# A change to a kernel

A Trainium2 kernel in raw Bass. Each change is traced through the code before it is run; then its result is given, and at the end why.

## The inputs

The reference program's inputs, by name, type and shape:

~~~text
x: float32 [12500, 64]
src: int32 [212500]
dst: int32 [212500]
edge_attr_64: float32 [212500, 64]
edge_weight1: float32 [212500, 1]
L0_gnn_conv1_Wl: float32 [64, 64]
L0_gnn_conv1_bl: float32 [64]
L0_gnn_conv1_Wr: float32 [64, 64]
L0_gnn_mlp_W1: float32 [64, 64]
L0_gnn_mlp_b1: float32 [64]
L0_gnn_mlp_W2: float32 [64, 64]
L0_gnn_mlp_b2: float32 [64]
L0_gnn_conv2_Wl: float32 [64, 64]
L0_gnn_conv2_bl: float32 [64]
L0_gnn_conv2_Wr: float32 [64, 64]
L1_gnn_u: float32 [16, 64]
L1_gnn_W1: float32 [128, 64]
L1_gnn_b1: float32 [64]
L1_gnn_g1: float32 [64]
L1_gnn_be1: float32 [64]
L1_gnn_W2: float32 [128, 64]
L1_gnn_b2: float32 [64]
L1_gnn_g2: float32 [64]
L1_gnn_be2: float32 [64]
L2_gnn_weight: float32 [64, 64]
L2_gnn_h_bias: float32 [64]
L3_gnn_W: float32 [64, 64]
L3_gnn_b: float32 [64]
~~~

## The kernel

This version passes the check below. Parts that the changes do not touch are left out, as marked.

~~~python
import concourse.bass as bass
from concourse import mybir
from contextlib import ExitStack
P = 128
N = 12500
E = 212500
H = 64
NT = -(-N // P)
NP = NT * P
C = 13
GROUPS = -(-E // (P * C))
ITERS = GROUPS // 2
# ... lines 13 to 15 left out
TB = 7
NB = NT // TB
BN = TB * P
# ... lines 19 to 34 left out
EARLY = NB - 1
# ... lines 36 to 38 left out
PART_SCALE = 4096.0
TOP = 16384.0
ROOT_E = 462
COUNT_UNIT = 2.0 ** -9
assert GROUPS == P and NB * TB == NT and NB % 2 == 0 and COARSE * FINE * SPAN == P * FC
W_CONV1, W_MLP1, W_MLP2, W_CONV2, W_L1X, W_L1E, W_L1Z, W_L2, W_L3 = 0, 1, 2, 4, 5, 6, 7, 8, 9
C_BL1, C_B1, C_B2, C_BZ, C_G2, C_BE2 = range(6)
R_B2, R_BL2, R_B1, R_HB, R_B3, R_G1, R_BE1 = range(7)
def gnn_program(nc, x_rows, x_feat, src_idx, dst_idx, src_flat, dst_flat, att, edge_feat, consts, valid, weights,
# ... lines 48 to 50 left out
    ALU, ACT, AX = mybir.AluOpType, mybir.ActivationFunctionType, mybir.AxisListType
    V, S, T = nc.vector, nc.scalar, nc.tensor
    ctx = ExitStack()
    with ctx:
        def sb(name, shape, dt=f32):
            return ctx.enter_context(nc.sbuf_tensor(name, shape, dt))
        def sem(name):
            return ctx.enter_context(nc.semaphore(name))
        def sems(name, n=2):
            return [sem(f"{name}{i}") for i in range(n)]
# ... lines 61 to 82 left out
        ident, iota0 = cst[:, 0, :], cst[:, 1, :]
# ... lines 84 to 86 left out
        ones = sb("ones", [P, P])
        wts = sb("wts", [P, weights.shape[1], H])
# ... lines 89 to 97 left out
        dinv = sb("dinv", [P, NT])
# ... lines 99 to 101 left out
        stats = sb("stats", [H, 2 * NB, 6])
        sta = area[:, 0:2 * BN].rearrange("p (s n) -> p s n", s=2)
        stb = area[:, 2 * BN:4 * BN].rearrange("p (s n) -> p s n", s=2)
        nod = area[:, 4 * BN:4 * BN + 6 * TB * H].rearrange("p (s a t f) -> p s a t f", s=2, a=3, f=H)
        ln = sb("ln", [P, 2, 3, TB])
        eft = sta
# ... lines 108 to 152 left out
        scale = sb("scale", [P, 2, 2])
        chk = sb("chk", [P, 4])
        ok_i = sb("ok_i", [1, 1], i32)
        ident_h = sb("ident_h", [P, 2, P], f16)
# ... lines 157 to 162 stand in the diff
        scaled_in = [emsg[:, 0, :, :], emsg[:, 1, :, :], accum[:, 0, :, :], accum[:, 1, :, :]]
        values_in = [t[:, h, 0:C * H].rearrange("p (c f) -> p c f", f=H) for t in (stb, sta) for h in range(2)]
        def onehots_of(t, kind=f8):
            return t.bitcast(kind).rearrange("p (c w) -> p c w", w=W)
# ... lines 167 to 169 left out
        block_rows = sta[:, 0, :].bitcast(f16).rearrange("p (u t a f) -> p u t a f", u=2, t=TB, a=2)
        FEW = 10
        sums_a, sums_b = wide[:, NT * H:NT * H + FEW * TB * H], area[:, 2 * BN:2 * BN + (NB - FEW) * TB * H]
        need = sb("need", [1, EARLY, EACH])
        reach = sb("reach", [1, GROUPS - BEFORE])
        chk_n = sb("chk_n", [1, 2])
        banks = ctx.enter_context(nc.psum_tensor("banks", [P, 8, 512], f32))
        bank = [banks[:, i, :] for i in range(8)]
# ... lines 178 to 185 left out
        s_dst, s_par, s_att, s_xf, s_deg = sem("dst_in"), sem("params_in"), sem("att_in"), sem("xfeat_in"), sem("deg_moved")
        s_set = sem("constants_set")
        s_pair = sem("edge_weights_in")
        s_lim = sem("setup_steps")
        s_win = sem("windows_known")
        s_gate = sem("gate")
        s_pre = sem("pass_prepared")
        s_shift = s_norm = sem("windows_shifted_or_weights_centred")
        s_pass = sem("pass_done")
        s_table = sem("table_stored")
        s_weighed = sem("onehots_placed")
        def hold(eng, s, value):
            eng.wait_ge(s, value)
            eng.sem_inc(s_gate, 1)
        class Pass:
            def __init__(self, name, gathers=True, sums=True):
# ... lines 202 to 205 left out
                self.onehot = sem(f"{name}_onehot")
                self.summed = sem(f"{name}_summed")
                self.added = sem(f"{name}_added")
# ... lines 209 to 213 left out
        s_emm = sem("edge_product")
        s_eh = sem("edge_act")
        s_esq = sem("edge_squared")
        s_eacc = sems("edge_accumulated")
        s_est = sems("edge_stored")
        s_hl, s_mul = sems("act_loaded", RING), sem("act_scaled")
        s_mad, s_msg = sem("act_shifted"), sem("message")
        s_oh, s_hi, s_lo = sems("message_onehots_moved", RING), sem("message_high"), sem("message_low")
        s_fold = sem("residual_steps")
        s_mean, s_zmean = sem("mean_steps"), sem("z_means")
        b_half, b_heads, b_res = sem("b_x_halves_in"), sem("b_lists_in"), sem("b_rows_in")
        b_find, b_fine, b_tab = sem("b_search_steps"), sem("b_fine_heads_in"), sem("b_fine_table")
        b_raw = sems("b_spans_in")
        b_pre, b_turn, b_ready = sem("b_fields"), sem("b_turned"), sem("b_fields_by_edge")
        b_oh, b_mm, b_ev = sem("b_onehot_steps"), sem("b_products"), sem("b_counts")
        b_st = sems("b_stored")
        b_sum, b_kept = sem("b_conv1_sums"), sem("b_conv1_kept")
        x_mm, x_ev, x_top, y_top = sem("x_products"), sem("x_kept"), sem("x_scale_steps"), sem("y_scale_steps")
        s_ok_in, s_ok = sem("counts_check_steps"), sem("counts_checked")
        h_in = [sems(f"h_slot{u}_half_in") for u in range(2)]
# ... lines 234 to 239 stand in the diff
        class Turns:
            def __init__(self, name, steps, stores=True, of=None):
                self.steps = steps
                self.turn = sems(f"{name}_turn") if of is None else of.turn
                if stores:
                    self.stored = sems(f"{name}_stored") if of is None else of.stored
            def wait(self, eng, i, h, step):
                eng.wait_ge(self.turn[h], i * self.steps + step)
                if eng is nc.scalar or eng is nc.gpsimd:
                    eng.sem_inc(s_gate, 1)
        def done(ins, d, h):
            ins.then_inc(d.turn[h], 1)
        d_conv1, d_z, d_l1, d_l2 = (Turns("d_conv1", 7), Turns("d_z", 3, stores=False), Turns("d_l1", 15),
                                    Turns("d_l2", 13))
        d_norm = Turns("d_norm", 11, of=d_l1)
        d_mlp, d_dense = Turns("d_mlp", 11, stores=False), Turns("d_dense", 20)
        d_conv2 = Turns("d_conv2", 18, of=d_dense)
        DENSE_PERIOD = 120
# ... lines 258 to 265 stand in the diff
            eng.wait_ge(s_win, 1)
            return eng.value_load(span_i[0:1, 0:1], min_val=0, max_val=NP) // W + 1
        def group(t, g):
            return t[bass.ds(g, 1), :, :].rearrange("a p c -> (a p) c")
        def load_lists(sp, n_win, used, edge=False):
# ... lines 271 to 281 left out
        def gather(pool, p, n_win, windows, table, used, before, to=gath):
# ... lines 283 to 312 left out
        def add_windows(dve, p, n_win, before, width=H, weigh=False, scale=None):
# ... lines 314 to 373 left out
        def by_tile(t, b):
            return t[:, bass.ds(b * TB, TB)].rearrange("p (t o) -> p t o", o=1).to_broadcast([P, TB, H])
# ... lines 376 to 379 left out
        def nb(h, j):
            return bank[4 * h + j]
        def nodes(h, j):
            return nb(h, j)[:, 0:TB * H].rearrange("p (t f) -> p t f", t=TB)
        def halves(t, h, lo, hi):
            return [t[lo:hi, h, j * HB:(j + 1) * HB] for j in range(2)]
        def turns(eng, d, steps, place=lambda step: step, period=None, written_out=False):
            period = period or d.steps
            lag = period // 2
            even = [(place(step), 0, 0, step, work) for step, work in steps]
            odd = [(place(step) + lag, 1, 0, step, work) for step, work in steps if place(step) + lag <= period]
            late = [(place(step) + lag - period, 1, 1, step, work) for step, work in steps if place(step) + lag > period]
            def run(i, parts):
                for _, h, back, step, work in sorted(parts, key=lambda part: part[:2]):
                    d.wait(eng, i - back, h, step)
                    ins = work(2 * (i - back) + h, h)
                    if ins is None:
                        eng.sem_inc(d.turn[h], 1)
                    else:
                        done(ins, d, h)
            run(0, even + odd)
            if written_out:
                for i in range(1, DITERS):
                    run(i, even + odd + late)
            else:
                with eng.Fori(1, DITERS) as i:
                    run(i, even + odd + late)
            run(DITERS, late)
        def open_turns(pe, d):
            for h in range(2):
                pe.sem_inc(d.turn[h], 1)
# ... lines 411 to 428 left out
        def node_by_feat(src):
            def work(b, h):
                for t in range(TB):
                    j, at = divmod(t, 4)
                    last = T.matmul(nb(h, 1 + j)[H:P, at * P:(at + 1) * P], nod[:, h, src, t, :], ident,
                                    start=True, stop=True)
                return last
            return work
        def take_feat(b, h):
            S.copy(sta[H:P, h, 0:4 * P], nb(h, 1)[H:P, 0:4 * P])
            return S.copy(sta[H:P, h, 4 * P:BN], nb(h, 2)[H:P, 0:3 * P])
        def times_w(w):
            def work(b, h):
                for t in range(TB):
                    last = T.matmul(nb(h, 3)[:, t * H:(t + 1) * H], sta[H:P, h, t * P:(t + 1) * P], wts[H:P, w, :],
                                    start=True, stop=True)
                return last
            return work
        def sums_to_sta(b, h):
# ... lines 448 to 461 left out
        def ln_scale(to):
            def work(b, h):
                return V.tensor_tensor(nod[:, h, to, :, :], nod[:, h, 1, :, :], over_features(ln[:, h, 1, :]),
                                       ALU.mult)
            return work
        def keep_resid(b, h):
            return S.copy(tiles(resid, b), nod[:, h, 1, :, :])
        def ln_dve(first):
            return [(first, ln_sum), (first + 1, ln_center), (first + 3, ln_var), (first + 5, ln_rstd)]
        def ln_act(first):
            return [(first + 2, ln_square), (first + 4, ln_std)]
        def add_resid(b, h, j=0):
            return V.tensor_tensor(nod[:, h, 1, :, :], nodes(h, j), tiles(resid, b), ALU.add)
# ... lines 475 to 492 left out
        def scale_dve(dve, w, src, s):
            V.tensor_reduce(top[:, w:w + 1], src, AX.XY, ALU.max, apply_absolute_value=True).then_inc(s, 1)
            dve.wait_ge(s, 2)
            V.tensor_reduce(scale[0:1, w, 0:1], bank[7][0:1, 0:P], AX.X, ALU.max).then_inc(s, 1)
# ... lines 497 to 499 left out
            V.reciprocal(scale[0:1, w, 0:1], scale[0:1, w, 1:2]).then_inc(s, 1)
            dve.wait_ge(s, 6)
            V.tensor_copy(scale[:, w, :], bank[7][:, P:P + 2]).then_inc(s, 1)
        def scale_pe(pe, w, s):
            pe.wait_ge(s, 1)
            T.matmul(bank[7][0:1, 0:P], top[:, w:w + 1], ident, start=True, stop=True).then_inc(s, 1)
            pe.wait_ge(s, 5)
            T.matmul(bank[7][:, P:P + 2], ones[0:1, :], scale[0:1, w, :], start=True, stop=True).then_inc(s, 1)
# ... lines 508 to 534 left out
        def coarse_dve(dve):
# ... lines 536 to 549 left out
            V.tensor_reduce(found[:, 0, :], head_cmp, AX.X, ALU.add).then_inc(b_find, 1)
# ... lines 551 to 554 left out
        def fine_dve(dve):
# ... lines 556 to 560 left out
            V.tensor_reduce(found[:, 1, :], fine_cmp, AX.X, ALU.add).then_inc(b_find, 1)
# ... lines 562 to 568 left out
        def fields_dve(dve, b, u, nth):
# ... lines 570 to 585 left out
            V.tensor_reduce(caught[:, bass.ds(b, 1)], r_v, AX.X, ALU.add).then_inc(b_pre, 1)
# ... lines 587 to 612 left out
        def build_pe(pe):
            def turn(b):
# ... lines 615 to 670 left out
        def counts_in(sp, k, each=None):
# ... lines 672 to 687 left out
        def product(pe, k, i, t, to, of, end):
            u, n = t % 2, ND_PAIR // 2 * (DITERS * k + i) + t // 2
            for half in range(2):
                hold(pe, h_in[u][half], 16 * (n + 1))
                for s in range(half * NT // 2, (half + 1) * NT // 2):
                    last = T.matmul(to, tile_in[u].bitcast(f8)[:, s * P:(s + 1) * P],
                                    of[:, s, :, :].rearrange("p a f -> p (a f)"),
                                    start=(s == 0 and end), stop=(s == NT - 1))
                last.then_inc(h_mm[k], 1)
        def times_counts(pe, k, src):
            for i in range(DITERS):
                for t in range(2 * TB):
                    hold(pe, h_red[k - 1], 2 * TB * i + t + 1)
                    to = bank[t % 2][:, 0:2 * H]
                    T.matmul(to, ident_h[:, 1, :], parts[src][:, 2 * TB * i + t, :, :].rearrange("p a f -> p (a f)"),
                             start=True, stop=False)
                    product(pe, k, i, t, to, parts[src], False)
            pe.wait_ge(h_mm[k], 2 * ND_PAIR * DITERS + 4)
            pe.sem_inc(h_mm[k + 1], 4)
        def hop_dve(dve, k, to):
            dve.sem_inc(h_red[k - 1], 2)
            def tile(i, t):
                u, at, b = t % 2, bass.ds(2 * TB * i + t, 1), 4 * (2 * TB * i + t)
                hold(dve, h_mm[k], 2 * (ND_PAIR * i + t) + 6)
                V.tensor_reduce(nod[:, u, 0, 0, :], bank[u][:, 0:2 * H].rearrange("p (a f) -> p f a", a=2),
                                AX.X, ALU.add).then_inc(h_dve[k - 1], 1)
                hold(dve, h_dve[k - 1], b + 1)
                dve.sem_inc(h_red[k - 1], 1)
                V.tensor_scalar(nod[:, u, 1, 0, :], nod[:, u, 0, 0, :], dinv2[:, at], 1.0 / COUNT_UNIT,
                                ALU.mult, ALU.mult).then_inc(h_dve[k - 1], 1)
                hold(dve, h_dve[k - 1], b + 2)
                def part(a):
                    return parts[to][:, at, a, :].rearrange("p t f -> p (t f)")
                V.tensor_copy(part(0), nod[:, u, 1, 0, :]).then_inc(h_dve[k - 1], 1)
                hold(dve, h_dve[k - 1], b + 3)
                V.tensor_tensor(part(1), nod[:, u, 1, 0, :], part(0), ALU.subtract).then_inc(h_dve[k - 1], 1)
            with dve.Fori(0, DITERS) as i:
                for t in range(2 * TB):
# ... lines 726 to 732 stand in the diff
                work(b, 1).then_inc(l_turn, 1)
        def part_load(act, b, j):
            n = NB * b + j
# ... lines 736 to 738 left out
        def high_of_block(k):
            return lambda b, h: V.tensor_copy(block_rows[:, k % 2, :, 0, :], nod[:, h, 0, :, :])
        def low_of_block(k):
            return lambda b, h: V.tensor_tensor(block_rows[:, k % 2, :, 1, :], nod[:, h, 0, :, :],
                                                block_rows[:, k % 2, :, 0, :], ALU.subtract)
        def keep_block(k):
            return lambda b, h: S.copy(parts[0][:, bass.ds(b * TB, TB), :, :], block_rows[:, k % 2, :, :, :])
        def early_act(act, b, k, groups):
# ... lines 747 to 753 stand in the diff
                if k == EARLY:
                    act.wait_ge(f_sc, j + 1)
                    S.copy(tiles(parts_of(1, 0), j), nod[:, j % 2, 0, :, :]).then_inc(f_hi, 1)
        def part_product(pe, b, k, j, last_block=False):
# ... lines 758 to 764 stand in the diff
                    T.matmul(to, ident_h[:, 1, :], parts[0][:, j * TB + t, :, :].rearrange("p a f -> p (a f)"),
                             start=True, stop=False)
                for s in range(TB):
                    last = T.matmul(to, part_in[u].bitcast(f8)[:, t, s * P:(s + 1) * P],
                                    block_rows[:, k % 2, s, :, :].rearrange("p a f -> p (a f)"),
                                    start=(s == 0 and not last_block), stop=(s == TB - 1))
            last.then_inc(c_mm, 1)
        def att_group(pe, q, k, h):
            hold(pe, p_att.added, q + 1)
            hold(pe, p_att.onehot, q + 1)
            pe.wait_ge(p_att.rows_in[h], 16 * C * (k + 1))
# ... lines 776 to 791 stand in the diff
            with pe.Fori(0, EARLY // 2) as i:
                for s in range(2 * EACH):
                    att_group(pe, BEFORE + 2 * EACH * i + s, BEFORE // 2 + EACH * i + s // 2, s % 2)
                    step(2 * i + s // EACH, s // EACH, s % EACH)
            for s in range(EACH - 1):
                q = BEFORE + EACH * (EARLY - 1) + s
                att_group(pe, q, q // 2, q % 2)
                step(EARLY - 1, EARLY - 1, s)
            pe.wait_ge(p_att.summed, GROUPS + RING)
            pe.sem_inc(h_mm[1], 1)
            step(EARLY, EARLY, 0)
            for j in range(NB):
                part_product(pe, EARLY, EARLY, j, last_block=True)
                if j == NB - 2:
                    pe.wait_ge(c_mm, NB * EARLY + j + 3)
# ... lines 807 to 812 stand in the diff
            dve.sem_inc(p_att.added, 2)
            dve.sem_inc(c_ev, 3)
            def place(q, h):
# ... lines 816 to 835 left out
            def part_added(b, j):
                n, u = NB * b + j, j % 2
                hold(dve, c_mm, n + 3)
                hold(dve, c_ev, 2 * n + 3)
                V.tensor_tensor(hop_sums(j), hop_sums(j), hi_lo(u, 1)[:, :, 0, :], ALU.add).then_inc(c_ev, 1)
                hold(dve, c_ev, 2 * n + 4)
# ... lines 842 to 851 stand in the diff
            V.memset(sums_b, 0.0).then_inc(s_pre, 1)
            dve.wait_ge(s_pre, 9)
            with dve.Fori(0, BEFORE // 2) as i:
# ... lines 855 to 857 left out
            with dve.Fori(0, EARLY // 2) as i:
# ... lines 859 to 863 left out
            for s in range(EACH - 1):
                q = BEFORE + EACH * (EARLY - 1) + s
# ... lines 866 to 868 left out
                step(EARLY - 1, EARLY - 1, s)
            step(EARLY, EARLY, 0)
# ... lines 871 to 874 left out
            for j in range(NB):
                part_added(EARLY, j)
                dve.wait_ge(c_ev, 2 * (NB * EARLY + j) + 5)
                if j >= 2:
                    dve.wait_ge(f_lo, j - 1)
                V.scalar_tensor_tensor(nod[:, j % 2, 0, :, :], hop_sums(j), 1.0 / COUNT_UNIT, by_tile(dinv2, j), ALU.mult,
# ... lines 881 to 883 left out
            to_parts(NB - 1)
# ... lines 885 to 890 left out
        def edges_to_sums_sp(sp, n_win, early=False):
# ... lines 892 to 925 left out
        def _(sp):
# ... lines 927 to 934 left out
            for t, src in ((wts[:, :, :], weights), (col[:, :], cols), (row[:, :, :], rows), (val[:, :], valid)):
# ... lines 936 to 948 left out
            with sp.If(ok > 0):
# ... lines 950 to 953 left out
                def store_last(i, h):
                    hold(sp, d_dense.turn[h], i * d_dense.steps + 1)
# ... lines 956 to 964 left out
                back_to_rows(sp)
                edges_to_sums_sp(sp, n_win, early=True)
                counts_in(sp, 1)
# ... lines 968 to 974 stand in the diff
                for h in range(2):
                    store_out(DITERS, h)
                for h in range(2):
                    sp.wait_ge(d_out.stored[h], 16 * DITERS + 16)
# ... lines 979 to 997 left out
        def edges_to_sums_pool(pool, n_win, tables, before, early=False):
# ... lines 999 to 1001 left out
            def scaled(s, k, q):
                hold(pool, s_hl[s], 16 * (k + 1))
                hold(pool, s_msg, q + 1)
                pool.tensor_tensor(scaled_in[s], values_in[s], bn[:, 1:2, :].to_broadcast([P, C, H]), ALU.mult)\
                    .then_inc(s_mul, 1)
            pool.sem_inc(s_mul, RING if early else 2)
            if early:
                with pool.Fori(0, ITERS // 2) as j:
                    for s in range(RING):
                        scaled(s, j, RING * j + s)
            else:
                with pool.Fori(0, n_win) as w:
                    with pool.Fori(0, ITERS) as i:
                        for h in range(2):
                            scaled(h, w * ITERS + i, 2 * (w * ITERS + i) + h)
# ... lines 1017 to 1022 left out
        def _(pool):
            pool.iota(thr[:, :], pattern=[[P * D, BATCHES]], base=0, channel_multiplier=D,
                      allow_small_or_imprecise_dtypes=True).then_inc(s_set, 1)
            pool.memset(ones[:, :], 1.0).then_inc(s_set, 1)
# ... lines 1027 to 1031 left out
            pool.iota(need[:, :, :], pattern=[[BN, EARLY], [0, EACH]], base=BN, channel_multiplier=0,
# ... lines 1033 to 1050 left out
        def _(act):
# ... lines 1052 to 1063 left out
            S.activation(dinv[:, :], dinv2[:, :], ACT.Sqrt).then_inc(s_dg, 1)
# ... lines 1065 to 1101 left out
            def z_silu(b, h):
                return S.activation(sta[0:H, h, :], blk(feat, 0, H, b), ACT.Silu, scale=bnz[:, 2:3], bias=bnz[:, 3:4])
# ... lines 1104 to 1107 left out
            def edges_to_sums_act(n_win, early=False):
# ... lines 1109 to 1147 left out
                turns(act, d_z, [(2, z_to_feat)])
# ... lines 1149 to 1151 left out
                if early:
                    turns(act, d_norm, [(1, silu_in_place), (5, ln_square), (7, ln_std)])
                else:
                    turns(act, d_l1, [(1, z_silu), *ln_act(4), (11, keep_resid), (13, take_feat)])
            n_win = n_windows(act)
            ok = counts_hold(act)
            with act.If(ok > 0):
                turns(act, d_dense, [*ln_act(7), (14, keep_resid), (16, take_feat), (17, sta_to_root)],
                      DENSE_AT.get, DENSE_PERIOD)
                edges_to_sums_act(n_win, early=True)
                with act.Fori(0, EARLY // 2) as i:
                    for k in range(2):
# ... lines 1164 to 1170 stand in the diff
                S.activation(dinv[:, :], dinv2[:, :], ACT.Sqrt).then_inc(s_dg, 1)
                act.wait_ge(s_pass, 2)
                turns(act, d_conv2, [(1, root_to_sta), *ln_act(5), (12, keep_resid), (14, take_feat),
                                     (15, sta_to_root)])
                edges_to_sums_act(n_win)
                act.wait_ge(s_pass, 4)
                turns(act, d_l2, [(1, sums_to_sta), *ln_act(4), (11, keep_resid), (13, keep_hop)])
                for k in range(2):
                    act.wait_ge(s_pass, 5 + k)
                    turns(act, d_hop[k], [(1, sums_to_sta), (5, keep_hop)])
                act.wait_ge(s_pass, 7)
                turns(act, d_hop[2], [(1, sums_to_sta), (6, take_feat), *ln_act(10)])
        @block.tensor
        def _(pe):
            pe.wait_ge(s_set, 6)
            pe.wait_ge(b_find, 3)
            T.matmul(bank[4][:, 0:COARSE], ones[0:COARSE, :], iota_w[0:COARSE, 0, 0:COARSE], start=True, stop=True)\
                .then_inc(b_find, 1)
            pe.wait_ge(s_lim, 3)
            T.matmul(bank[0][:, 0:P], diag[:, :], ident, start=True, stop=True)
            T.matmul(bank[1][:, 0:P], base_f[:, :], ident, start=True, stop=True).then_inc(s_lim, 1)
            pe.wait_ge(s_lim, 8)
            pe.wait_ge(s_set, 6)
            T.matmul(bank[2][:, 0:P], ones[:, :], diag[:, :], start=True, stop=True)
            T.matmul(bank[3][0:1, 0:P], lim[:, 2:3], ident, start=True, stop=True).then_inc(s_lim, 1)
# ... lines 1196 to 1199 left out
            for g in range(NB):
                half, at = divmod(g, NB // 2)
# ... lines 1202 to 1211 left out
            T.matmul(bank[7][0:NT, 0:P], rmean[:, :], ident, start=True, stop=True).then_inc(s_dg, 2)
            pe.wait_ge(s_ok_in, 3)
            T.matmul(bank[6][:, 0:3], ones[:, :], chk[:, 0:3], start=True, stop=True)
            T.matmul(bank[6][0:1, P:2 * P], chk[:, 1:2], ident, start=True, stop=True).then_inc(s_ok_in, 1)
            def mlp_by_feat(b, h):
                for t in range(TB):
                    last = T.matmul(nb(h, t // 4)[0:H, (t % 4) * P:(t % 4 + 1) * P], nod[:, h, 0, t, :], ident,
                                    start=True, stop=True)
                return last
            def mlp_layer(w, to, src):
                def work(b, h):
                    pe.sem_inc(s_gate, 1)
                    for j in range(2):
                        last = T.matmul(nb(h, to + j)[0:H, 0:HB], wts[0:H, w, :], halves(src, h, 0, H)[j],
# ... lines 1226 to 1228 left out
            def mlp_by_node(b, h):
                for t in range(TB):
                    last = T.matmul(nb(h, 2 + t // 4)[:, (t % 4) * P:(t % 4 + 1) * P], sta[0:H, h, t * P:(t + 1) * P],
                                    wxy[0:H, 2:4, :].rearrange("p a f -> p (a f)"), start=True, stop=True)
                return last
            open_turns(pe, d_mlp)
            turns(pe, d_mlp, [(3, mlp_by_feat), (5, mlp_layer(W_MLP1, 2, sta)), (7, mlp_layer(W_MLP2, 0, stb)),
                              (9, mlp_by_node)])
            scale_pe(pe, 1, y_top)
            def conv1(b, h):
                hold(pe, s_mean, 6 * ((b - h) // 2) + 5 + h)
                for j in range(2):
                    last = T.matmul(nb(h, j)[0:H, 0:HB], wts[:, W_CONV1, :], blk(feat, 0, P, b, j),
                                    start=True, stop=True)
                return last
            def mlp1(b, h):
                pe.sem_inc(s_gate, 1)
                for j in range(2):
                    last = T.matmul(nb(h, 2 + j)[0:H, 0:HB], wts[0:H, W_MLP1, :], halves(sta, h, 0, H)[j],
                                    start=True, stop=True)
                return last
            def mlp2(b, h):
                for t in range(TB):
                    T.matmul(nb(h, 2)[:, t * H:(t + 1) * H], stb[0:H, h, t * P:(t + 1) * P], wts[0:H, W_MLP2, :],
                             start=True, stop=True)
                for j in range(2):
                    last = T.matmul(nb(h, j)[:, 0:HB], wts[0:H, W_MLP2:W_MLP2 + 2, :].rearrange("p a f -> p (a f)"),
                                    halves(stb, h, 0, H)[j], start=True, stop=True)
                return last
            def conv2(b, h):
                for t in range(TB):
                    last = T.matmul(nb(h, 0)[:, t * H:(t + 1) * H], sta[:, h, t * P:(t + 1) * P], wts[:, W_CONV2, :],
                                    start=True, stop=True)
                return last
            def dense(k, of, first, last):
                def work(b, h):
                    for t in range(first, last):
                        to = nb(h, t // 4)[:, (t % 4) * P:(t % 4 + 1) * P]
                        if k > 0:
                            T.matmul(to, ident_h[:, 1, :],
                                     of[:, bass.ds(TB * b + t, 1), :, :].rearrange("p t a f -> p (t a f)"),
                                     start=True, stop=False)
                        product(pe, k, (b - h) // 2, TB * h + t, to, of, k == 0)
                return work
            def zlin(b, h):
                hold(pe, s_zmean, b + 1)
                for j in range(2):
                    last = T.matmul(nb(h, j)[0:H, 0:HB], wts[:, W_L1Z, :], blk(feat, 0, P, b, j), start=True, stop=True)
                return last
            def rows_and_product(b, h):
                for t in range(TB):
                    last = T.matmul(nb(h, t // 4)[:, (t % 4) * P:(t % 4 + 1) * P], feat[:, b * BN + t * P:b * BN + (t + 1) * P],
                                    w_norm[:, :, :].rearrange("p a f -> p (a f)"), start=True, stop=True)
                return last
            def edges_to_sums_pe(early=False):
                def add_up(n, src, first, last):
                    for lo, hi in ((0, CA), (CA, C)):
                        ins = T.matmul(bank[n][:, 0:(hi - lo) * H], ones[:, :],
                                       src[:, lo:hi, :].rearrange("p c f -> p (c f)"),
                                       start=first and lo == 0, stop=last and hi == C)
                    return ins
# ... lines 1290 to 1295 stand in the diff
                add_up(4, accum[:, 0, :, :], True, False)
                add_up(5, accum[:, 0, :, :], True, False)
                with pe.Fori(0, ITERS) as i:
# ... lines 1299 to 1331 left out
                open_turns(pe, d_z)
                turns(pe, d_z, [(1, zlin)])
                open_turns(pe, d_l1)
                if early:
                    pe.wait_ge(s_norm, 6)
                    for b in range(NB):
                        d_norm.wait(pe, b // 2, b % 2, 2)
                        done(rows_and_product(b, b % 2), d_norm, b % 2)
                else:
                    turns(pe, d_l1, [(2, feat_by_node), (11, node_by_feat(1)), (14, times_w(W_L2))])
# ... lines 1342 to 1346 left out
            with pe.If(ok > 0):
                pe.wait_ge(y_top, 10)
                pe.sem_inc(h_mm[0], 4)
                open_turns(pe, d_dense)
                turns(pe, d_dense, [(1, dense(0, rows2, 0, 3)), (2, dense(0, rows2, 3, 5)),
                                    (3, dense(0, rows2, 5, TB)), (14, node_by_feat(1)),
                                    (17, times_w(W_L1X))], DENSE_AT.get, DENSE_PERIOD, written_out=True)
# ... lines 1354 to 1362 stand in the diff
                open_turns(pe, d_conv1)
                pe.wait_ge(s_xf, 16)
                turns(pe, d_conv1, [(1, conv1), (3, mlp1), (5, mlp2)])
                pe.wait_ge(s_deg, 64)
                pe.wait_ge(d_conv1.turn[0], DITERS * d_conv1.steps + 1)
                T.matmul(bank[2][:, 0:NT], diag[0:NT, :], ident[0:NT, 0:NT], start=True, stop=True).then_inc(s_dg, 1)
                sum_groups(pe, p_conv2, n_win, lambda h, c: gath[:, h, c, 0:H], gathered(p_conv2))
                open_turns(pe, d_conv2)
                turns(pe, d_conv2, [(3, conv2), (12, node_by_feat(1)), (15, times_w(W_L1X))])
                edges_to_sums_pe()
                open_turns(pe, d_l2)
                turns(pe, d_l2, [(2, feat_by_node)])
                for k in range(3):
                    sum_groups(pe, p_hop[k], n_win, lambda h, c: gath[:, h, c, 0:H], gathered(p_hop[k]))
                    open_turns(pe, d_hop[k])
                    turns(pe, d_hop[k], [(2, feat_by_node)]
                          + ([(5, node_by_feat(1)), (7, times_w(W_L3))] if k == 2 else []))
        @block.vector
        def _(dve):
# ... lines 1382 to 1386 left out
            V.tensor_reduce(diag[:, :], dst_f[:, :, :], AX.X, ALU.min).then_inc(s_lim, 1)
            V.tensor_reduce(base_f[:, :], dst_f[:, :, :], AX.X, ALU.max).then_inc(s_lim, 1)
            dve.wait_ge(s_lim, 4)
            V.tensor_reduce(lim[:, 0:1], bank[0][:, 0:P], AX.X, ALU.min).then_inc(s_lim, 1)
            V.tensor_reduce(lim[:, 1:2], bank[1][:, 0:P], AX.X, ALU.max).then_inc(s_lim, 1)
            dve.wait_ge(s_lim, 6)
            V.tensor_tensor(lim[:, 2:3], lim[:, 1:2], lim[:, 0:1], ALU.subtract).then_inc(s_lim, 1)
            V.tensor_scalar(diag[:, :], ident, lim[:, 0:1], None, ALU.mult).then_inc(s_lim, 1)
# ... lines 1395 to 1397 left out
            V.tensor_reduce(lim[0:1, 3:4], bank[3][0:1, 0:P], AX.X, ALU.max).then_inc(s_lim, 1)
# ... lines 1399 to 1407 left out
            V.tensor_copy(ident_h[:, 0, :], ident)
            V.tensor_scalar(ident_h[:, 1, :], ident, COUNT_UNIT, None, ALU.mult)
# ... lines 1410 to 1415 left out
            dve.wait_ge(x_ev, NB)
# ... lines 1417 to 1421 left out
            V.tensor_scalar(deg_n[:, :], deg_r[:, :], 1.0 / COUNT_UNIT, 1.0, ALU.mult, ALU.add).then_inc(s_dg, 1)
            V.tensor_scalar(rmean[:, :], deg_r[:, :], 1.0 / COUNT_UNIT, 1.0, ALU.mult, ALU.max).then_inc(s_dg, 1)
            V.tensor_reduce(chk[:, 0:1], caught[:, :], AX.X, ALU.add).then_inc(s_ok_in, 1)
            V.tensor_reduce(chk[:, 1:2], caught[:, :], AX.X, ALU.max).then_inc(s_ok_in, 1)
            V.tensor_reduce(chk[:, 2:3], deg_r[:, :], AX.X, ALU.add).then_inc(s_ok_in, 1)
            dve.wait_ge(s_dg, 2)
            V.reciprocal(dinv2[:, :], deg_n[:, :]).then_inc(s_dg, 1)
            V.reciprocal(rmean[:, :], rmean[:, :]).then_inc(s_dg, 1)
# ... lines 1430 to 1436 left out
            V.tensor_reduce(chk[0:1, 3:4], bank[6][0:1, P:2 * P], AX.X, ALU.max).then_inc(s_ok_in, 1)
# ... lines 1438 to 1448 left out
            V.tensor_reduce(chk_n[:, 0:1], reach[:, :], AX.X, ALU.min).then_inc(s_ok_in, 1)
# ... lines 1450 to 1464 left out
            turns(dve, d_mlp, [(1, mlp_mean), (2, mlp_plus), (11, keep_root)])
            for h in range(2):
                dve.wait_ge(d_mlp.turn[h], DITERS * d_mlp.steps + 1)
            scale_dve(dve, 1, y_lin, y_top)
            low_dve(dve, 1, rows2[:, :, 1, :], y_lin, rows2[:, :, 0, :], y_top)
            V.tensor_scalar(by_mean[:, 1, :], rmean[:, :], scale[:, 1, 1:2], 1.0 / COUNT_UNIT, ALU.mult, ALU.mult)\
# ... lines 1471 to 1477 left out
            def means(i):
# ... lines 1479 to 1481 left out
                for h in range(2):
                    rd = blk(rdeg, 0, H, 2 * i + h)
                    hold(dve, s_mean, 6 * i + 1 + h)
                    V.reciprocal(rd, rd).then_inc(s_mean, 1)
# ... lines 1486 to 1488 left out
            def plus_row(d, j, r):
                def work(b, h):
                    stored(dve, d, b, h)
                    return V.tensor_tensor(nod[:, h, 0, :, :], nodes(h, j), row_b(r), ALU.add)
                return work
            def mean_to_sta(b, h):
                return V.tensor_tensor(sta[0:H, h, :], blk(feat, 0, H, b), blk(rdeg, 0, H, b), ALU.mult)
# ... lines 1496 to 1499 left out
            def clear_padding(b, h):
                return V.tensor_tensor(nod[:, h, 0, :, :], nod[:, h, 0, :, :], by_tile(val, b), ALU.mult)
            def both_parts(k):
                def work(b, h):
                    hold(dve, h_mm[k], 2 * TB * (b + 1) + 4)
                    return V.tensor_reduce(nod[:, h, 1, :, :], hi_lo(h, 0).rearrange("p t a f -> p t f a"), AX.X, ALU.add)
                return work
            def to_mean(b, h):
                return V.tensor_tensor(nod[:, h, 1, :, :], nod[:, h, 1, :, :], by_tile(by_mean[:, 1, :], b), ALU.mult)
            def plus_resid(b, h):
                return V.tensor_tensor(nod[:, h, 1, :, :], nod[:, h, 1, :, :], tiles(resid, b), ALU.add)
            def edges_to_sums_dve(n_win, before, early=False):
                V.memset(accum[:, 0, :, :], 0.0).then_inc(s_eacc[0], 1)
                dve.sem_inc(s_eh, RING)
                if early:
                    V.memset(feat[0:H, :], 0.0).then_inc(s_pre, 1)
                    V.tensor_copy(iota_e, iota0).then_inc(s_pre, 1)
                    V.tensor_reduce(top[:, 0:1], row[:, R_G1, :], AX.X, ALU.max, apply_absolute_value=True).then_inc(s_pre, 1)
                    V.tensor_reduce(top[:, 1:2], row[:, R_BE1, :], AX.X, ALU.max, apply_absolute_value=True)\
                        .then_inc(s_pre, 1)
                    dve.wait_ge(s_pre, 4)
                    V.scalar_tensor_tensor(scale[:, 1, 0:1], top[:, 0:1], float(ROOT_E), top[:, 1:2], ALU.mult, ALU.add)\
                        .then_inc(s_pre, 1)
                    dve.wait_ge(s_pre, 5)
# ... lines 1524 to 1531 stand in the diff
                        hold(dve, p_edge.rows_in[h], 16 * C * (i + 1))
                        hold(dve, s_emm, q + 1)
                        hold(dve, s_est[h], 16 * i + 16)
                        hold(dve, s_eacc[1], q + 1)
                        for half, (lo, hi) in enumerate(((0, CA), (CA, C))):
                            last = V.tensor_tensor(
# ... lines 1538 to 1550 left out
                for n in range(2):
                    V.tensor_reduce(bn[:, 2 + n, :], bank[4 + n][:, 0:CA * H].rearrange("p (c f) -> p f c", f=H), AX.X,
# ... lines 1553 to 1561 left out
                V.reciprocal(bn[:, 2, :], bn[:, 2, :]).then_inc(s_bn, 1)
# ... lines 1563 to 1576 left out
                def message_sums():
                    V.tensor_reduce(top[:, 0:1], bn[:, 3, :], AX.X, ALU.max, apply_absolute_value=True).then_inc(s_bn, 1)
# ... lines 1579 to 1584 left out
                    V.reciprocal(scale[:, 0, 0:1], top[:, 0:1]).then_inc(s_bn, 1)
                    V.tensor_scalar(scale[:, 1, 1:2], top[:, 0:1], 1.0 / COUNT_UNIT, None, ALU.mult).then_inc(s_bn, 1)
# ... lines 1587 to 1604 left out
                    def turn(q, s):
# ... lines 1606 to 1645 left out
                for h in range(2):
                    dve.wait_ge(d_z.turn[h], DITERS * d_z.steps + 1)
                V.bn_stats(stats[:, 2 * NB - 1, :], feat[0:H, NP - HB:N]).then_inc(s_bnz, 1)
# ... lines 1649 to 1651 left out
                V.reciprocal(bnz[:, 2:3], bnz[:, 2:3]).then_inc(s_bnz, 1)
# ... lines 1653 to 1658 left out
                def row_sum(b, h):
                    return V.tensor_reduce(ln[:, h, 0, :], hi_lo(h, 0)[:, :, 0, :], AX.X, ALU.add)
# ... lines 1661 to 1671 left out
                if early:
                    dve.wait_ge(s_norm, 6)
                    turns(dve, d_norm, [(3, row_sum), (4, row_center), (6, ln_var), (8, ln_rstd), (9, row_scale),
                                        (10, product_scale), (11, product_bias)])
                else:
# ... lines 1677 to 1683 stand in the diff
                stored(dve, d_l2, b, h)
                return V.tensor_tensor(nod[:, h, 0, :, :], nod[:, h, 1, :, :], by_tile(dinv, b), ALU.mult)
            def plus_self(b, h):
                return V.tensor_tensor(nod[:, h, 1, :, :], nodes(h, 0), tiles(hop, b), ALU.add)
            def next_hop(d):
                def work(b, h):
                    stored(dve, d, b, h)
                    return V.tensor_tensor(nod[:, h, 0, :, :], nod[:, h, 1, :, :], by_tile(dinv2, b), ALU.mult)
                return work
            def last_hop(b, h):
                return V.tensor_tensor(nod[:, h, 1, :, :], nod[:, h, 1, :, :], by_tile(dinv, b), ALU.mult)
# ... lines 1695 to 1706 stand in the diff
            dve.wait_ge(s_dg, 9)
            ok = counts_hold(dve)
            with dve.If(ok > 0):
                turns(dve, d_dense, [(4, both_parts(0)), (5, to_mean), (6, plus_resid), *ln_dve(7), (13, ln_scale(1)),
                                     (19, plus_row(d_dense, 3, R_B1)), (20, clear_padding)],
                      DENSE_AT.get, DENSE_PERIOD)
                dve.wait_ge(s_deg, 32)
                edges_to_sums_dve(n_win, 0, early=True)
                dve.wait_ge(l_turn, L2_STEPS * NB + 1)
# ... lines 1716 to 1723 stand in the diff
                means(0)
                h_rows = plus_row(d_conv1, 2, R_B2)
                def rows_of_blocks(i):
# ... lines 1727 to 1738 left out
                V.reciprocal(dinv2[:, :], deg_n[:, :]).then_inc(s_dg, 1)
# ... lines 1740 to 1742 left out
                turns(dve, d_conv2, [(1, mean_to_sta), (4, add_resid), *ln_dve(5), (11, ln_scale(1)),
                                     (17, plus_row(d_conv2, 3, R_B1)), (18, clear_padding)])
                edges_to_sums_dve(n_win, 2)
                turns(dve, d_l2, [(3, add_resid), *ln_dve(4), (10, ln_scale(1)), (12, first_hop)])
                for k in range(2):
                    add_windows(dve, p_hop[k], n_win, 4 + k)
                    turns(dve, d_hop[k], [(3, plus_self), (4, next_hop(d_hop[k]))])
                add_windows(dve, p_hop[2], n_win, 6)
                turns(dve, d_hop[2], [(3, plus_self), (4, last_hop), (8, lambda b, h: add_resid(b, h, 3)),
                                      (9, plus_bias(R_B3)), *ln_dve(10), (16, result)])
# ... lines 1753 to 1805 left out
~~~

## The check

Each version is built for the chip and then run in the instruction-level simulator with its race detector on. The run must end, and the outputs must be finite and agree with the reference within bounds. A version can fail by a data race, a semaphore race, a deadlock, NaN or inf, wrong values, a read of memory that it has not written, or a refusal by the build. The simulator fills memory that was never written with NaN and refuses most reads of bytes that still belong to an earlier tile.

## Change 1, to the kernel above

~~~diff
--- before.py
+++ after.py
@@ -157,6 +157,7 @@
         tile_in = [flat_of(t)[:, 0:TW] for t in (gath, oneh)]
         parts = [t[:, 0:NT * H].bitcast(f16).rearrange("p (t a f) -> p t a f", a=2, f=H) for t in (wide, feat)]
         eps = sb("eps", [P, 1])
+        w3 = sb("w3", [P, 6])
         msg_oh = [flat_of(oneh)[:, s * C * W // 4:(s + 1) * C * W // 4] for s in range(RING)]
         msg_hi, msg_lo = [[flat_of(gath)[:, (2 * a + h) * C * H // 2:(2 * a + h + 1) * C * H // 2].bitcast(f16)
                            .rearrange("p (c f) -> p c f", f=H) for h in range(2)] for a in range(2)]
@@ -234,6 +235,7 @@
         h_mm, h_red, h_dve = sems("h_product", 3), sems("h_summed", 1), sems("h_steps", 1)
         s_mean_e = sem("edge_sums")
         l_turn = sem("l2_turn")
+        s_w3 = sem("last_weights_scale_steps")
         c_in, c_mm, c_ev = p_hop[0].rows_in, sem("part_product"), sem("part_half_added")
         f_sc, f_hi, f_lo = sem("first_hop_scaled"), sem("first_hop_high"), sem("first_hop_low")
         s_bn, s_bnz, s_dg = sem("bn_steps"), sem("bnz_steps"), sem("degree_steps")
@@ -258,8 +260,8 @@
         DENSE_AT = {1: 1, 2: 21, 3: 41, 4: 51, 5: 52, 6: 53, 7: 54, 8: 55, 9: 56, 10: 57, 11: 58, 12: 59, 13: 60,
                     14: 71, 16: 80, 17: 91, 19: 95, 20: 96}
         d_out = Turns("d_out", 16)
-        LAST_AT = {1: 1, 2: 21, 3: 41, 4: 51, 5: 52, 6: 71, 7: 80, 8: 91, 9: 95, 10: 96, 11: 97, 12: 98, 13: 99, 14: 100,
-                   15: 101, 16: 102}
+        LAST_AT = {1: 1, 2: 21, 3: 41, 4: 51, 5: 52, 6: 53, 7: 54, 8: 55, 9: 56, 10: 57, 11: 58, 12: 59, 13: 60}
+        d_last = Turns("d_last", 13, of=d_out)
         d_hop = [Turns("d_hop0", 5), Turns("d_hop1", 5), d_out]
         block = ctx.enter_context(nc.Block())
         def n_windows(eng):
@@ -726,7 +728,7 @@
                     tile(i, t)
         def parts_of(k, a):
             return parts[k][:, :, a, :]
-        L2_STEPS = 15
+        L2_STEPS = 18
         def l2_steps(eng, b, steps):
             for step, work in steps:
                 hold(eng, l_turn, L2_STEPS * b + step)
@@ -747,7 +749,7 @@
             part_load(act, b, 0)
             part_load(act, b, 1)
             hold(act, p_att.added, groups + 2)
-            l2_steps(act, b, [(1, sums_to_sta), *ln_act(4), (11, keep_resid), (15, keep_block(k))])
+            l2_steps(act, b, [(1, sums_to_sta), *ln_act(4), (11, keep_resid), (13, take_feat), (18, keep_block(k))])
             for j in range(NB):
                 if j + 2 < NB:
                     part_load(act, b, j + 2)
@@ -758,7 +760,7 @@
             n, u = NB * b + j, j % 2
             hold(pe, c_in[u], 16 * (NB // 2 * b + j // 2 + 1))
             hold(pe, c_ev, 2 * n + 1)
-            hold(pe, l_turn, L2_STEPS * b + (16 if last_block else 15))
+            hold(pe, l_turn, L2_STEPS * b + (19 if last_block else 18))
             for t in range(TB):
                 to = two_banks(u, 1)[:, t * P:(t + 1) * P]
                 if last_block:
@@ -776,16 +778,31 @@
             for c in range(C):
                 last = T.matmul(window[h][0:H, :], near[:, h, c, :], oneh[:, h, c, :], start=(c == 0), stop=(c == C - 1))
             last.then_inc(p_att.summed, 1)
+        def parts_at(k, st):
+            if k == EARLY or st < 2:
+                return range(0)
+            if k < EARLY - 1:
+                return range(2 * (st - 2), 2 * (st - 1))
+            return range(3 * (st - 2), 3 * (st - 1)) if st < 4 else range(2 * st - 2, 2 * st)
         def early_pe(pe):
             pe.sem_inc(p_att.summed, RING)
             pe.sem_inc(c_mm, 2)
             pe.sem_inc(l_turn, 1)
+            def rows_by_feat(b, h):
+                hold(pe, c_ev, 2 * NB * b + 3)
+                return node_by_feat(1)(b, h)
+            def last_weights(b, h):
+                for t in range(TB):
+                    last = T.matmul(nb(h, 0)[:, t * H:(t + 1) * H], sta[H:P, h, t * P:(t + 1) * P], wts[H:P, W_L3, :],
+                                    start=True, stop=True)
+                return last
             def step(b, k, st):
                 if st == 0:
                     l2_steps(pe, b, [(2, feat_by_node)])
-                elif st <= NB // 2:
-                    for j in (2 * st - 2, 2 * st - 1):
-                        part_product(pe, b, k, j)
+                if st == 1 or k == EARLY:
+                    l2_steps(pe, b, [(11, rows_by_feat), (14, last_weights)])
+                for j in parts_at(k, st):
+                    part_product(pe, b, k, j)
             with pe.Fori(0, BEFORE // 2) as i:
                 for h in range(2):
                     att_group(pe, 2 * i + h, i, h)
@@ -807,6 +824,9 @@
                     pe.sem_inc(h_mm[1], 3)
             pe.wait_ge(f_lo, NB)
         def early_dve(dve, l2_work):
+            def weighed_rows(b, h):
+                return V.scalar_tensor_tensor(nod[:, h, 0, :, :], nodes(h, 0), w3[:, 4:5], by_tile(dinv, b), ALU.mult, ALU.mult)
+            dve.wait_ge(s_w3, 8)
             V.memset(feat[0:H, :], 0.0).then_inc(s_pre, 1)
             V.tensor_copy(iota_p, iota0).then_inc(s_pre, 1)
             dve.wait_ge(s_pre, 7)
@@ -842,10 +862,11 @@
                 V.tensor_tensor(hop_sums(j), hop_sums(j), hi_lo(u, 1)[:, :, 1, :], ALU.add).then_inc(c_ev, 1)
             def step(b, k, st):
                 if st == 0:
-                    l2_steps(dve, b, [*l2_work, (13, high_of_block(k)), (14, low_of_block(k))])
-                elif st <= NB // 2:
-                    for j in (2 * st - 2, 2 * st - 1):
-                        part_added(b, j)
+                    l2_steps(dve, b, l2_work)
+                if st == 1 or k == EARLY:
+                    l2_steps(dve, b, [(15, weighed_rows), (16, high_of_block(k)), (17, low_of_block(k))])
+                for j in parts_at(k, st):
+                    part_added(b, j)
             for q in range(2):
                 place(q, q)
             V.memset(sums_a, 0.0).then_inc(s_pre, 1)
@@ -968,7 +989,7 @@
                 for h in range(2):
                     sp.sem_inc(d_out.stored[h], 16)
                 def store_out(i, h):
-                    hold(sp, d_out.turn[h], i * d_out.steps + 1)
+                    hold(sp, d_last.turn[h], i * d_last.steps + 1)
                     sp.dma_start(out[bass.ds((2 * i - 2 + h) * BN, BN), :].rearrange("(t p) f -> p t f", p=P),
                                  nod[:, h, 0, :, :]).then_inc(d_out.stored[h], 16)
                 counts_in(sp, 2, each=store_out)
@@ -1164,7 +1185,7 @@
                         early_act(act, 2 * i + k, k, BEFORE + EACH * (2 * i + k))
                 early_act(act, EARLY - 1, EARLY - 1, BEFORE + EACH * (EARLY - 1))
                 early_act(act, EARLY, EARLY, GROUPS)
-                turns(act, d_out, [(7, take_feat), *ln_act(10)], LAST_AT.get, DENSE_PERIOD)
+                turns(act, d_last, ln_act(7), LAST_AT.get, DENSE_PERIOD)
             with act.Else():
                 turns(act, d_conv1, [(2, relu(sta, 0, C_BL1)), (4, relu(stb, 2, C_B1)), (6, h_to_root)])
                 act.wait_ge(s_dg, 12)
@@ -1290,6 +1311,10 @@
                 if early:
                     pe.wait_ge(s_norm, 4)
                     T.matmul(bank[7][:, 0:H], diag[H:P, :], wts[H:P, W_L2, :], start=True, stop=True).then_inc(s_norm, 1)
+                    pe.wait_ge(s_w3, 1)
+                    T.matmul(bank[7][0:1, H:2 * H], w3[H:P, 0:1], ident[H:P, H:P], start=True, stop=True).then_inc(s_w3, 1)
+                    pe.wait_ge(s_w3, 5)
+                    T.matmul(bank[7][:, P:P + 2], ones[0:1, :], w3[0:1, 2:4], start=True, stop=True).then_inc(s_w3, 1)
                 pe.wait_ge(s_eacc[0], 1)
                 pe.wait_ge(s_pair, 32)
                 pe.sem_inc(s_eacc[1], 2)
@@ -1354,9 +1379,9 @@
                 edges_to_sums_pe(early=True)
                 times_counts(pe, 1, 1)
                 pe.wait_ge(h_dve[0], H_STEPS[0])
-                open_turns(pe, d_out)
-                turns(pe, d_out, [(1, dense(2, parts[0], 0, 3)), (2, dense(2, parts[0], 3, 5)),
-                                  (3, dense(2, parts[0], 5, TB)), (6, node_by_feat(1)), (8, times_w(W_L3))],
+                open_turns(pe, d_last)
+                turns(pe, d_last, [(1, dense(2, parts[0], 0, 3)), (2, dense(2, parts[0], 3, 5)),
+                                  (3, dense(2, parts[0], 5, TB))],
                       LAST_AT.get, DENSE_PERIOD, written_out=True)
             with pe.Else():
                 sum_groups(pe, p_conv1, n_win, lambda h, c: gath[:, h, c, :], gathered(p_conv1), width=P)
@@ -1524,8 +1549,19 @@
                     for lo in (0, H):
                         V.tensor_scalar(diag[H:P, lo:lo + H], ident[H:P, H:P], 1.0 / H, None, ALU.subtract).then_inc(s_norm, 1)
                         V.tensor_copy(w_norm[lo:lo + H, 0, :], ident[lo:lo + H, lo:lo + H]).then_inc(s_norm, 1)
+                    V.tensor_reduce(w3[H:P, 0:1], wts[H:P, W_L3, :], AX.X, ALU.max, apply_absolute_value=True)\
+                        .then_inc(s_w3, 1)
                     dve.wait_ge(s_norm, 5)
                     V.tensor_copy(w_norm[:, 1, :], bank[7][:, 0:H]).then_inc(s_norm, 1)
+                    dve.wait_ge(s_w3, 2)
+                    V.tensor_reduce(w3[0:1, 1:2], bank[7][0:1, H:2 * H], AX.X, ALU.max).then_inc(s_w3, 1)
+                    dve.wait_ge(s_w3, 3)
+                    V.tensor_scalar(w3[0:1, 3:4], w3[0:1, 1:2], 1e-30, 8.0 / PART_SCALE, ALU.max, ALU.mult).then_inc(s_w3, 1)
+                    dve.wait_ge(s_w3, 4)
+                    V.reciprocal(w3[0:1, 2:3], w3[0:1, 3:4]).then_inc(s_w3, 1)
+                    dve.wait_ge(s_w3, 6)
+                    V.tensor_copy(w3[:, 4:5], bank[7][:, P:P + 1]).then_inc(s_w3, 1)
+                    V.tensor_scalar(w3[:, 5:6], bank[7][:, P + 1:P + 2], 1.0 / COUNT_UNIT, None, ALU.mult).then_inc(s_w3, 1)
                 with dve.Fori(0, ITERS) as i:
                     for h in range(2):
                         q = 2 * i + h
@@ -1677,7 +1713,7 @@
                     turns(dve, d_l1, [(3, add_resid), *ln_dve(4), (10, ln_scale(1)), (15, plus_row(d_l1, 3, R_HB))])
                 dve.wait_ge(s_att, 16)
                 if early:
-                    early_dve(dve, [(3, add_resid), *ln_dve(4), (10, ln_scale(1)), (11, scaled)])
+                    early_dve(dve, [(3, add_resid), *ln_dve(4), (10, ln_scale(1))])
                 else:
                     add_windows(dve, p_att, n_win, before + 1, weigh=True)
             def first_hop(b, h):
@@ -1695,12 +1731,9 @@
             def result(b, h):
                 stored(dve, d_hop[2], b, h)
                 return ln_scale(0)(b, h)
-            def scaled(b, h):
-                return V.scalar_tensor_tensor(nod[:, h, 0, :, :], nod[:, h, 1, :, :], PART_SCALE, by_tile(dinv, b),
-                                              ALU.mult, ALU.mult)
             def last_scaled(b, h):
-                return V.scalar_tensor_tensor(nod[:, h, 1, :, :], nod[:, h, 1, :, :], 1.0 / (PART_SCALE * COUNT_UNIT),
-                                              by_tile(dinv, b), ALU.mult, ALU.mult)
+                return V.scalar_tensor_tensor(nod[:, h, 1, :, :], nod[:, h, 1, :, :], w3[:, 5:6], by_tile(dinv, b), ALU.mult,
+                                              ALU.mult)
             def result_d(b, h):
                 stored(dve, d_out, b, h)
                 return ln_scale(0)(b, h)
@@ -1716,8 +1749,8 @@
                 fold_bias(R_B3)
                 dve.wait_ge(s_fold, 3)
                 hop_dve(dve, 1, 0)
-                turns(dve, d_out, [(4, both_parts(2)), (5, last_scaled), (9, lambda b, h: add_resid(b, h, 3)),
-                                   *ln_dve(10), (16, result_d)], LAST_AT.get, DENSE_PERIOD)
+                turns(dve, d_last, [(4, both_parts(2)), (5, last_scaled), (6, plus_resid), *ln_dve(7), (13, result_d)],
+                      LAST_AT.get, DENSE_PERIOD)
             with dve.Else():
                 add_windows(dve, p_conv1, n_win, 0, width=P)
                 dve.wait_ge(s_deg, 48)
~~~

### Trace

1. The hunks in order.
- New SBUF tile `w3` [P, 6]; new semaphore `s_w3`.
- `LAST_AT` shrinks to 13 steps; `d_last` shares `turn` and `stored` with `d_out`.
- `L2_STEPS` 15 to 18 (`l_turn`).
- `early_act`: `take_feat` at 13, `keep_block` at 18.
- `part_product`: `l_turn` holds 19/18.
- `parts_at`, `rows_by_feat` (banks 5, 6), `last_weights` (bank 4); PE `step` regrouped.
- `early_dve`: `weighed_rows`, wait `s_w3` 8; DVE `step` regrouped.
- `store_out` counts with `d_last.steps`.
- ACT, PE and DVE final turns move to `d_last`.
- PE: two matmuls into bank 7. DVE: the `w3` chain.
- `scaled` removed; `last_scaled` reads `w3[:, 5:6]`.

2. The `l_turn` chain, h = 1 always (`work(b, 1).then_inc(l_turn, 1)`). PE opens with 1. Each step holds at 18b + step, then adds 1.
- ACT 1; PE 2; DVE 3, 4, 5; ACT 6; DVE 7; ACT 8; DVE 9, 10. The value is 11 after `ln_scale(1)`.
- At 11 both `keep_resid` (ACT) and `rows_by_feat` (PE) run: values 12 and 13.
- `take_feat` holds at 13, so it needs both. PE 14, DVE 15, 16, 17, ACT 18.
- Count per block: 10 + 2 + 6 = 18. The value ends at 18b + 19, which is step 1 of the next block.
- Does anything wait at 12, which either increment could meet? No printed hold uses 12. In the old chain the two step-11 increments likewise led to a hold at 13. The count is closed by `(13, take_feat)`.
- `part_product` at 18 follows `low_of_block`; at 19 it follows `keep_block`. `L2_STEPS * NB + 1` = 253 is the final value.

3. Bank 7 in the `w3` chain. The PE lines:
`T.matmul(bank[7][:, 0:H], ...).then_inc(s_norm, 1)` brings `s_norm` to 5.
`pe.wait_ge(s_w3, 1)` then `T.matmul(bank[7][0:1, H:2 * H], ...)`.
The DVE lines in order: the `tensor_reduce` into `w3[H:P, 0:1]` (`s_w3` becomes 1), `dve.wait_ge(s_norm, 5)`, `V.tensor_copy(w_norm[:, 1, :], bank[7][:, 0:H]).then_inc(s_norm, 1)`.
Is the second matmul ordered against that copy? The matmul needs only `s_w3` ≥ 1, raised by the reduce issued before the copy. The copy needs only `s_norm` ≥ 5, raised by the first matmul. PE does not wait for `s_norm` 6 here, and DVE waits for `s_w3` 2 only after the copy. So both become ready with no semaphore between them.

4. Footprints of that pair. The matmul writes bank 7, partition 0, columns 64..127, bytes 256..511. The copy reads bank 7, partitions 0..127, columns 0..63, bytes 0..255. The bytes are disjoint; bank 7 × quadrant 0 is common. The Trainium skill, "PSUM — Partial Sum Buffer", states that two engines on one bank × quadrant collide even at disjoint columns, and that guarding goes by bank × quadrant. In `scale_pe`/`scale_dve` each bank 7 access is fenced by a wait on the previous one; this pair has no such fence. An unordered TensorE write and VectorE read of one bank × quadrant stands.

5. The rest of the chain. The reduce of `bank[7][0:1, H:2 * H]` follows `s_w3` 2. `w3[0:1, 3:4]` follows 3, the reciprocal into column 2 follows 4. The third matmul waits for 5, by which time DVE has passed three waits on its own later instructions; it reads columns 2:4, both written. The copies into columns 4 and 5 follow 6 and bring the count to 8, met by `dve.wait_ge(s_w3, 8)`. Operands: `w3[H:P, 0:1]` and `ident[H:P, H:P]` both start at partition 64, output at partition 0, fp32. The two matmuls that write bank 7 back to back both use rows 64..127, so one row tile. The third uses row 0 but stands behind waits.

6. Banks 4, 5, 6 in the early loop. `hi_lo` and `two_banks` are left out, so their banks for (u, 1) cannot be read off. If they cover banks 5, 6 for u = 1, `rows_by_feat` is fenced by `hold(pe, c_ev, 2 * NB * b + 3)`: `c_ev` opens at 3 and gains 2 per part, so 28b + 3 means all parts of block b − 1 are added. For b = 0 it is 3, for b = 13 it is 367. `part_product` of block b holds at 18b + 18, after `take_feat` (13) has read them. `last_weights` overwrites bank 4 at 14, long after `add_resid` read it at 3; `weighed_rows` reads at 15, and the next `feat_by_node` waits for 18(b+1) + 2.

7. `take_feat` writes `sta[H:P, 1, :]` at 13; `last_weights` reads it at 14. `block_rows` lies in `sta[:, 0, :]`, a different half. `values_in` also views `sta`; the lines ending its use before `early_act` are left out.

8. `parts_at` coverage. For k = 0, 1 inside `Fori`: st 2..8 give j 0..13, which needs EACH ≥ 9. `att_group` covers BEFORE + EACH·12 + EACH − 1 = 128 groups; EACH and BEFORE are left out; EACH = 9 gives BEFORE = 12, an even number as `BEFORE // 2` needs. For k = 12, st runs 0..7: st 2 gives 0..2, st 3 gives 3..5, st 4 gives 6, 7, st 7 gives 12, 13. That layout fits EACH = 9 exactly. For k = 13, st = 0 runs both `l2_steps` groups and no parts; the explicit loops follow.

9. Deadlock? At st 1 PE holds `l_turn` 18b + 11, reached by DVE at its st 0, which needs PE step 2 from st 0. DVE at st 1 holds 15, needing ACT 13 and PE 14; ACT passes 13 with only `l_turn` holds. The interleaved `place`/add lines of DVE are left out; the printed holds form no cycle.

10. `d_last`: PE 1, 2, 3; DVE 4, 5, 6, 7, 8; ACT 9; DVE 10; ACT 11; DVE 12, 13. `dense` returns None, so the sequencer increments, and `both_parts(2)` is fenced by its `h_mm[2]` hold. All 13 keys are in `LAST_AT`; the largest place plus lag is 120 ≤ 120, so `late` is empty. The removed steps 6..9 took only their own turn waits. `stored(dve, d_out, ...)` is left out; it shares the semaphores.

11. Values. Forward scale 4096/(8·max|W3|), inverse 8·max|W3|/4096 × 1/`COUNT_UNIT`, matching the old factor pair. The hops act on nodes and `W_L3` on features, so they commute. A 64-term product of normalised rows of norm at most 8 is bounded by 8 · 8·max · 512/max = 32768, inside fp16.

12. Weighing. Counts, coverage and values close. The fault on the printed lines is step 3: the matmul into `bank[7][0:1, H:2 * H]` and the copy out of `bank[7][:, 0:H]` are unordered on every schedule, early in the `ok` branch. The doubt is whether the detector judges by bank or by bytes. The forecast is a PSUM bank conflict.

Verdict before the run: it fails with a data race (chance of passing: 35 in 100).

### Result

The version failed with a data race.

~~~text
PsumBankConflict: PSUM bank conflict (core 0): DVE READ(banks) and the earlier PE WRITE(banks) both use PSUM bank 7, partitions 0-31, and nothing orders them: the earlier instruction is PE instruction #22979 and engine DVE is only synchronized with PE instructions through #22978.
Prior Instruction I-19938 :  PE Matmult wait:S[last_weights_scale_steps]>=1 out=[dt.float32@banks_set+3648:[[4096, 1], [1, 64]]] in=[dt.float32@cst_set+16448:[[256, 64], [1, 64]], dt.float32@w3_set+384:[[6, 64], [1, 1]]] start_tensor_calc=True stop_tensor_calc=True tile_size=(64, 32) tile_position=(64, 0)  update:S[last_weights_scale_steps]++1
Current Instruction I-47522 : DVE TensorCopy wait:S[windows_shifted_or_weights_centred]>=5 out=[dt.float32@w_norm_set+64:[[128, 128], [1, 64]]] in=[dt.float32@banks_set+3584:[[4096, 128], [1, 64]]]  update:S[windows_shifted_or_weights_centred]++1
~~~

## Trying a fix

Step 3 found it: the PE write at `banks_set+3648` is the `w3` matmul (`s_w3` ≥ 1), the DVE read at +3584 the `w_norm` copy (`s_norm` ≥ 5), both in bank 7. The matmul must wait for that copy, whose completion brings `s_norm` to 6.

~~~diff
--- before.py
+++ after.py
@@ -1313,4 +1313,5 @@
                     T.matmul(bank[7][:, 0:H], diag[H:P, :], wts[H:P, W_L2, :], start=True, stop=True).then_inc(s_norm, 1)
                     pe.wait_ge(s_w3, 1)
+                    pe.wait_ge(s_norm, 6)
                     T.matmul(bank[7][0:1, H:2 * H], w3[H:P, 0:1], ident[H:P, H:P], start=True, stop=True).then_inc(s_w3, 1)
                     pe.wait_ge(s_w3, 5)
~~~

Four DVE steps, the first matmul and the copy bring `s_norm` to 6. The copy needs only that first matmul, so the new wait closes no cycle, and the later bank 7 accesses already alternate behind `s_w3` waits. What remains is a fault further on that this early stop hid, in the regrouped blocks, in left-out bank views or in the fp16 range. The printed counts close, so passing is likelier than not. Chance of passing: 77 in 100.

The patched version passed the check.

The pass confirms that the missing order was the fault, within the simulator; the patched version was not run on a chip. The wait cures it: the `w3` matmul now starts after the copy has read bank 7, giving up only an overlap of the two that is not allowed. Another place, untested, is DVE: the `w3` reduce behind the copy and a wait for `s_norm` 6. The left-out bank views remain unread.

## Why change 1 failed

Two engines must be kept apart per PSUM bank and quadrant, not per address, as the Trainium skill, "PSUM — Partial Sum Buffer", states. In the original kernel no printed TensorE write to bank 7 came directly after the `W_L2` matmul, so the copy had nothing to collide with there. A chip would be harmed if the two overlap (not run): that page reports the collision error and wrong data for the reader, here `w_norm`.

The trace in hindsight. Step 3 found the unordered pair and step 4 supplied the bank × quadrant rule. The message settles step 12's doubt: for two engines in PSUM the detector judges by bank and quadrant, not by bytes.

False: step 5, "DVE has passed three waits on its own later instructions". Of the waits for `s_w3` 2, 3 and 4, the first is met by the PE matmul and only the other two by DVE's own instructions; the third matmul is still ordered behind the copy. Step 2's counts hold, and so does step 11's 32768, which recounts as 8 · 8·max · 512/max.

Steps 6, 7, 8, 9 and 10 rested in part on left-out lines (`hi_lo`, `two_banks`, EACH, `stored`); EACH = 9 was inferred. The trace named no second fault, and the pass of the patched version closes those doubts for the simulator only.

To carry over. When a change adds an access to a PSUM bank that another engine also uses, as here a matmul into free columns beside a read, check that semaphores order the two wherever they share a bank and a quadrant. A wait on an instruction issued before the read does not cover the read.
